# A change to a kernel

A Trainium2 kernel in Tile for eight cores. Each change is traced through the code before it is run; then its result is given, and at the end why.

## The inputs

From the reference program:

~~~python
kernel_name = 'mk_conv_seq_d2_conv_nchw64_a5f704'
~~~

The reference program's inputs, by name, type and shape, before any split over the cores:

~~~text
x: bfloat16 [8, 64, 64, 64]
L0_conv_wq: bfloat16 [64, 64]
L0_conv_bq: bfloat16 [64]
L0_conv_wk: bfloat16 [64, 64]
L0_conv_bk: bfloat16 [64]
L0_conv_wv: bfloat16 [64, 64]
L0_conv_bv: bfloat16 [64]
L1_conv_move1: bfloat16 [1, 64, 1, 1]
L1_conv_w1: bfloat16 [64, 64, 1, 1]
L1_conv_cb1: bfloat16 [64]
L1_conv_gamma1: bfloat16 [64]
L1_conv_beta1: bfloat16 [64]
L1_conv_rm1: bfloat16 [64]
L1_conv_rv1: bfloat16 [64]
L1_conv_move3: bfloat16 [1, 64, 1, 1]
L1_conv_w3: bfloat16 [64, 64, 3, 3]
L1_conv_cb3: bfloat16 [64]
L1_conv_gamma3: bfloat16 [64]
L1_conv_beta3: bfloat16 [64]
L1_conv_rm3: bfloat16 [64]
L1_conv_rv3: bfloat16 [64]
L1_conv_move5: bfloat16 [1, 64, 1, 1]
L1_conv_w5: bfloat16 [64, 64, 5, 5]
L1_conv_cb5: bfloat16 [64]
L1_conv_gamma5: bfloat16 [64]
L1_conv_beta5: bfloat16 [64]
L1_conv_rm5: bfloat16 [64]
L1_conv_rv5: bfloat16 [64]
L1_conv_gw: bfloat16 [64, 16]
L1_conv_gb: bfloat16 [64]
~~~

## The kernel

This version passes the check below.

~~~python
from concourse import mybir, bass, masks
from concourse.replica_groups import get_cc_xor_peer_info
F = mybir.ActivationFunctionType
A = mybir.AluOpType
AX = mybir.AxisListType
BF = mybir.dt.bfloat16
F32 = mybir.dt.float32
ET = mybir.EngineType
PADW = 68
BIG = 1e30
SEGS = [(0, 3, 3, 0)] + [(8 * g - 2, 8 * g + 2, 4, 256 * g - 64) for g in range(1, 7)] + [(54, 56, 2, 1728), (58, 61, 3, 1856)]
PIECES = [(0, 192, (0, 1)), (192, 256, (1, 2)), (448, 512, (2, 4)), (960, 768, (4, 7)), (1728, 320, (7, 9))]
QG = [(512 * i, 512) for i in range(7)] + [(3584, 256), (3840, 256)]
def input_shard_spec():
    return {"x": (("core_a", "core_b", "hbm"), None, None, None)}
def kernel(tc, ins, outs):
    nc = tc.nc
    with (
        tc.tile_pool(name="cst", bufs=1) as cst,
        tc.tile_pool(name="wk", bufs=2) as wk,
        tc.tile_pool(name="ex", bufs=8) as ex,
        tc.tile_pool(name="ps", bufs=3, space=bass.MemoryType.PSUM) as ps,
        tc.tile_pool(name="pa", bufs=1, space=bass.MemoryType.PSUM) as pa,
        tc.tile_pool(name="pm", bufs=1, space=bass.MemoryType.PSUM) as pm,
        tc.manual_schedule(engines={ET.PE, ET.Activation, ET.DVE}),
    ):
        def misc(name):
            return pm.tile([128, 512], F32, name=name, tag="misc")
        def psS():
            return ps.tile([128, 2, 512], F32, name="S", tag="S")
        mm = nc.tensor.matmul
        xr = ins["x"].rearrange("b c h w -> (b c) (h w)").rearrange("c (h t) -> h c t", h=2)
        X = cst.tile([128, 2048], BF, name="X")
        Wqk = cst.tile([64, 3, 64], BF, name="Wqk")
        nc.sync.dma_start(X[:, 0:1024], xr[:, :, 0:1024])
        nc.sync.dma_start(X[:, 1024:2048], xr[:, :, 1024:2048])
        nc.sync.dma_start(Wqk[:, 1, :], ins["L0_conv_wk"][:, :])
        nc.sync.dma_start(Wqk[:, 0, :], ins["L0_conv_wq"][:, :])
        idf = cst.tile([128, 128], F32, name="idf")
        masks.make_identity(nc, idf[:])
        nc.gpsimd.dma_start(Wqk[:, 2, :], ins["L0_conv_wv"][:, :])
        P = cst.tile([64, 32], BF, name="P")
        order = ["L0_conv_bq", "L0_conv_bv"]
        for n in ("cb", "gamma", "beta", "rm", "rv", "move"):
            order += [f"L1_conv_{n}{k}" for k in (1, 3, 5)]
        NT = {1: 1, 3: 9, 5: 25}
        WK = {k: cst.tile([64, 64, NT[k]], BF, name=f"WK{k}") for k in (1, 3, 5)}
        def ld_param(j):
            src = ins[order[j]]
            if len(src.shape) == 4:
                src = src.rearrange("a c h w -> (a h w c)")
            nc.sync.dma_start(P[:, j:j + 1], src[:, None])
        ld_param(0)
        for k in (5, 3, 1):
            nc.sync.dma_start(WK[k][:], ins[f"L1_conv_w{k}"].rearrange("o i a b -> o i (a b)"))
        for j in range(1, 20):
            ld_param(j)
        GD = cst.tile([64, 2, 64], BF, name="GD")
        nc.gpsimd.memset(GD[:], 0.0)
        for g in range(4):
            nc.sync.dma_start(P[g * 16:(g + 1) * 16, 20:21],
                              ins["L1_conv_gb"].rearrange("(j g) -> g j", g=4)[g, :, None])
        for g in range(4):
            for d in range(2):
                nc.sync.dma_start(GD[g * 16:(g + 1) * 16, d, g * 16:(g + 1) * 16], ins["L1_conv_gw"][g * 16:(g + 1) * 16, :])
        warm = cst.tile([128, 1], F32, name="warm")
        nc.vector.memset(warm[:], 0.0)
        nc.scalar.activation(warm[:], warm[:], F.Exp)
        wz = cst.tile([128, 512], BF, name="wz")
        nc.vector.memset(wz[:], 0.0)
        def warm_pe(n):
            mwz = psS()
            for _ in range(n):
                mm(mwz[:, 0, :], lhsT=wz[:, 0:128], rhs=wz[:], start=True, stop=True)
        warm_pe(8)
        AT = cst.tile([128, 2, 128], BF, name="AT")
        WV = cst.tile([128, 2, 64], BF, name="WV")
        g2 = cst.tile([128, 2], BF, name="g2")
        nc.vector.memset(AT[:], 0.0)
        nc.vector.memset(WV[:], 0.0)
        nc.vector.memset(g2[:], 0.0)
        id2 = cst.tile([128, 2, 128], BF, name="id2")
        nc.gpsimd.memset(id2[:], 0.0)
        idb = cst.tile([64, 64], BF, name="idb")
        idh = cst.tile([128, 128], BF, name="idh")
        onesr = cst.tile([1, 128], F32, name="onesr")
        nc.vector.memset(onesr[:], 1.0)
        V = cst.tile([128, 32, 65], BF, name="V")
        nc.gpsimd.memset(V[:, :, 64:65], 1.0)
        xs = cst.tile([128, 2], F32, name="xs")
        xm = cst.tile([128, 1], F32, name="xm")
        def xsum(q):
            xj = wk.tile([128, 1024], BF, name="xj")
            nc.vector.tensor_scalar(xj[:], X[:, q * 1024:(q + 1) * 1024], -1.0 / 4096.0, None, op0=A.mult, op1=A.add, accum_out=xs[:, q:q + 1])
        xsum(0)
        nc.vector.tensor_copy(idb[:], idf[0:64, 0:64])
        xsum(1)
        nc.vector.tensor_tensor(xm[:], xs[:, 0:1], xs[:, 1:2], op=A.add)
        mv = psS()
        for h in range(2):
            mm(mv[h * 64:h * 64 + 64, 0, 0:64], lhsT=Wqk[:, 2, :], rhs=idb[:], start=True, stop=True)
        mA = misc("mA")
        for h in range(2):
            mm(mA[h * 64:h * 64 + 64, 0:128], lhsT=Wqk[:, 0, :], rhs=Wqk[:, 1, :].unsqueeze(1).to_broadcast([64, 2, 64]), start=True, stop=True)
        AMf = cst.tile([128, 128], F32, name="AMf")
        nc.scalar.activation(AMf[:], mA[:, 0:128], F.Copy, scale=0.125)
        for h in range(2):
            nc.vector.tensor_scalar(AT[h * 64:h * 64 + 64, h, :], mA[h * 64:h * 64 + 64, 0:128], 0.125, None, op0=A.mult)
        for h in range(2):
            nc.vector.tensor_copy(WV[h * 64:h * 64 + 64, h, :], mv[h * 64:h * 64 + 64, 0, 0:64])
        warm_pe(2)
        tp0 = psS()
        mc = psS()
        mm(mc[:, 0, 0:1], lhsT=AMf[:], rhs=xm[:], start=True, stop=True)
        mm(tp0[:, 0, :], lhsT=AT[:, 0, :], rhs=X[:, 0:512], start=True, stop=True)
        c0 = cst.tile([128, 1], F32, name="c0")
        nc.vector.tensor_copy(c0[:], mc[:, 0, 0:1])
        T = cst.tile([128, 4096], BF, name="T")
        nc.scalar.activation(T[:, 0:512], tp0[:, 0, :], F.Identity, bias=c0[:])
        nc.vector.tensor_copy(idh[:], idf[:])
        warm_pe(2)
        def t_proj(i, n=2):
            tp = psS()
            for u in range(n):
                mm(tp[:, u, :], lhsT=AT[:, (i + u) // 4, :], rhs=X[:, ((i + u) % 4) * 512:((i + u) % 4) * 512 + 512], start=True, stop=True)
            nc.vector.tensor_scalar(T[:, i * 512:(i + n) * 512], tp[:, 0:n, :].rearrange("p u t -> p (u t)"), c0[:], None, op0=A.add)
        def v_proj(r):
            vp = psS()
            for b in range(8):
                j = r * 8 + b
                mm(vp[:, b // 4, (b % 4) * 128:(b % 4 + 1) * 128], lhsT=X[:, j * 128:(j + 1) * 128], rhs=WV[:].rearrange("p h c -> p (h c)"),
                   start=(b % 4 == 0), stop=(b % 4 == 3), skip_group_check=True)
            nc.vector.tensor_copy(V[:].rearrange("p (h j) c -> p j h c", h=2)[:, r * 8:r * 8 + 8, :, 0:64],
                                  vp[:].rearrange("p a (b h c) -> p (a b) h c", b=4, h=2))
        QD = cst.tile([128, 8], F32, name="QD")
        MV = cst.tile([128, 2], F32, name="MV")
        MB = cst.tile([128, 2], F32, name="MB")
        inv = cst.tile([64, 3], F32, name="inv")
        Q = cst.tile([64, 8], F32, name="Q")
        Pf = cst.tile([64, 21], F32, name="Pf")
        GW = cst.tile([128, 2, 4, 16], F32, name="GW")
        yc = cst.tile([128, 1], F32, name="yc")
        idf2 = cst.tile([64, 2, 64], F32, name="idf2")
        def pv(i):
            return Pf[:, 2 + 3 * i:5 + 3 * i]
        def params():
            for d in range(2):
                for h in range(2):
                    nc.gpsimd.tensor_copy(id2[h * 64:h * 64 + 64, h, d * 64:d * 64 + 64], idf[h * 64:h * 64 + 64, h * 64:h * 64 + 64])
                nc.gpsimd.tensor_copy(idf2[:, d, :], idf[0:64, 0:64])
            nc.gpsimd.tensor_copy(Pf[:], P[:, 0:21])
            hm = cst.tile([64, 3], F32, name="hm")
            nc.gpsimd.memset(hm[:], -0.5)
            t3 = cst.tile([64, 3], F32, name="t3")
            nc.gpsimd.tensor_scalar(t3[:], pv(4), 1e-5, None, op0=A.add)
            nc.gpsimd.tensor_tensor(inv[:], t3[:], hm[:], op=A.pow)
            nc.gpsimd.tensor_tensor(inv[:], inv[:], pv(1), op=A.mult)
            b3 = cst.tile([64, 3], F32, name="b3")
            nc.gpsimd.tensor_tensor(b3[:], pv(0), pv(3), op=A.subtract)
            nc.gpsimd.tensor_tensor(b3[:], b3[:], inv[:], op=A.mult)
            nc.gpsimd.tensor_tensor(b3[:], b3[:], pv(2), op=A.add)
            b1 = cst.tile([64, 1], F32, name="b1")
            nc.gpsimd.tensor_tensor(b1[:], b3[:, 0:1], b3[:, 1:2], op=A.add)
            nc.gpsimd.tensor_tensor(b1[:], b1[:], b3[:, 2:3], op=A.add)
            nc.gpsimd.tensor_scalar(Q[:, 0:1], b1[:], 0.5, None, op0=A.mult)
            nc.gpsimd.tensor_copy(Q[:, 1:4], pv(5))
            nc.gpsimd.tensor_scalar(Q[:, 4:5], Pf[:, 1:2], 2.0, None, op0=A.mult)
            nc.gpsimd.tensor_scalar(Q[:, 5:6], Pf[:, 20:21], 0.5, None, op0=A.mult)
        def params2():
            mq = misc("mq")
            mm(mq[:, 0:6], lhsT=idf2[:], rhs=Q[:, 0:6], start=True, stop=True)
            nc.vector.tensor_copy(QD[:, 0:6], mq[:, 0:6])
            nc.vector.tensor_copy(MV[0:64, 0:1], QD[0:64, 3:4])
            nc.vector.tensor_copy(MV[64:128, 0:1], QD[64:128, 2:3])
            nc.vector.tensor_copy(MV[0:64, 1:2], QD[0:64, 1:2])
            nc.vector.tensor_copy(MV[64:128, 1:2], QD[64:128, 3:4])
        def gate_w():
            mg = misc("mg")
            mm(mg[:, 0:64], lhsT=GD[:], rhs=idb[:], start=True, stop=True)
            for d in range(2):
                nc.vector.tensor_copy(GW[:, d, :, :], mg[:, 0:64].rearrange("p (j g) -> p g j", g=4))
        un = {}
        def un_g():
            mkq = misc("mkq")
            for h in range(2):
                mm(mkq[h * 64:h * 64 + 64, 0:1], lhsT=Wqk[:, 1, :], rhs=P[:, 0:1], start=True, stop=True)
            for h in range(2):
                nc.vector.scalar_tensor_tensor(g2[h * 64:h * 64 + 64, h:h + 1], c0[h * 64:h * 64 + 64, :], -8.0, mkq[h * 64:h * 64 + 64, 0:1], op0=A.mult, op1=A.add)
        def un_z():
            mz = misc("mz")
            for j in range(16):
                mm(mz[:, 2 * j:2 * j + 2], lhsT=X[:, j * 128:(j + 1) * 128], rhs=g2[:], start=(j == 0), stop=(j == 15), skip_group_check=True)
            z = cst.tile([128, 32], F32, name="z")
            nc.vector.tensor_copy(z[:], mz[:, 0:32])
            zm = cst.tile([128, 1], F32, name="zm")
            nc.vector.reduce_max(zm[:], z[:], axis=AX.X)
            un["z"], un["zm"] = z, zm
        def un_m():
            mzt = misc("mzt")
            mm(mzt[0:1, 0:128], lhsT=un["zm"][:], rhs=idf[:], start=True, stop=True)
            nzm = cst.tile([1, 1], F32, name="nzm")
            nc.vector.tensor_reduce(nzm[:], mzt[0:1, 0:128], axis=AX.X, op=A.max, negate=True)
            un["nzm"] = nzm
        def un_b():
            mzb = misc("mzb")
            mm(mzb[:, 0:1], lhsT=onesr[:], rhs=un["nzm"][:], start=True, stop=True)
            nzb = cst.tile([128, 1], F32, name="nzb")
            nc.vector.tensor_copy(nzb[:], mzb[:, 0:1])
            un["nzb"] = nzb
        def un_e():
            ez = cst.tile([128, 32], BF, name="ez")
            nc.scalar.activation(ez[:], un["z"][:], F.Exp, bias=un["nzb"][:])
            un["ez"] = ez
        def un_v():
            mu = misc("mu")
            for b in range(32):
                j, h = divmod(b, 2)
                mm(mu[0:1, 0:65], lhsT=un["ez"][:, b:b + 1], rhs=V[:, h * 16 + j, :], start=(b == 0), stop=(b == 31))
            ur = cst.tile([1, 2, 64], F32, name="ur")
            for d in range(2):
                nc.vector.tensor_copy(ur[:, d, :], mu[0:1, 0:64])
            us = cst.tile([1, 1], F32, name="us")
            nc.vector.reciprocal(us[:], mu[0:1, 64:65])
            un["ur"], un["us"] = ur, us
        def un_y():
            mub = misc("mub")
            mm(mub[:, 0:1], lhsT=un["ur"][:], rhs=un["us"][:], start=True, stop=True)
            nc.vector.tensor_tensor(yc[:], mub[:, 0:1], QD[:, 4:5], op=A.add)
            nc.vector.tensor_scalar(MB[:], MV[:], yc[:], None, op0=A.add)
        xq = cst.tile([128, 2048], BF, name="xq")
        tq = cst.tile([128, 2048], BF, name="tq")
        ind = cst.tile([128, 2], BF, name="ind")
        rc2 = cst.tile([128, 2], F32, name="rc2")
        flag = cst.tile([1, 1], mybir.dt.int32, name="flag")
        def sq_x():
            nc.gpsimd.memset(ind[:], 0.0)
            for h in range(2):
                nc.gpsimd.memset(ind[h * 64:h * 64 + 64, h:h + 1], 1.0)
            nc.gpsimd.tensor_tensor(xq[:], X[:], X[:], op=A.mult)
        def sq_t():
            for h in range(2):
                th = T[h * 64:h * 64 + 64, h * 2048:h * 2048 + 2048]
                nc.gpsimd.tensor_tensor(tq[h * 64:h * 64 + 64, :], th, th, op=A.mult)
        def rc_norm():
            mr = misc("mr")
            for u, src in enumerate((xq, tq)):
                for j in range(16):
                    mm(mr[:, u * 32 + 2 * j:u * 32 + 2 * j + 2], lhsT=src[:, j * 128:(j + 1) * 128], rhs=ind[:],
                       start=(u == 0 and j == 0), stop=(u == 1 and j == 15), skip_group_check=True)
            nc.vector.reduce_max(rc2[:], mr[:, 0:64].rearrange("p (u j) -> p u j", u=2), axis=AX.X)
        def rc_flag():
            mr = misc("mr2")
            for u in range(2):
                mm(mr[0:1, u * 128:(u + 1) * 128], lhsT=rc2[:, u:u + 1], rhs=idf[:], start=(u == 0), stop=(u == 1), skip_group_check=True)
            r2 = cst.tile([1, 2], F32, name="r2")
            nc.vector.reduce_max(r2[:], mr[0:1, 0:256].rearrange("p (u j) -> p u j", u=2), axis=AX.X)
            nc.vector.tensor_tensor(r2[:, 0:1], r2[:, 0:1], r2[:, 1:2], op=A.mult)
            nc.vector.tensor_scalar(r2[:, 0:1], r2[:, 0:1], 3600.0, 0.0, op0=A.is_le, op1=A.is_equal)
            nc.vector.tensor_copy(flag[:], r2[:, 0:1])
        taps = []
        for dy in range(3):
            for dx in range(3):
                taps.append((0, dy, dx, (5, dy * 5 + dx), (3, dy * 3 + dx)))
        for dy, dx in [(0, 3), (1, 3), (2, 3), (3, 0), (3, 2), (4, 0), (4, 2)]:
            taps.append((1, dy, dx, (5, dy * 5 + dx), (5, dy * 5 + dx + 1)))
        taps.append((2, 2, 2, (1, 0), (5, 24)))
        taps.append((1, 3, 4, (5, 19), None))
        sc = cst.tile([64, 3], F32, name="sc")
        nmean = cst.tile([64, 3], F32, name="nmean")
        WS = cst.tile([64, 18, 2, 64], BF, name="WS")
        WC = cst.tile([128, 18, 64], BF, name="WC")
        SG = {}
        def w_abs(ki, k):
            nc.vector.tensor_reduce(sc[:, ki:ki + 1], WK[k][:].rearrange("o i t -> o (i t)"), axis=AX.X, op=A.add, apply_absolute_value=True)
        def w_mean(ki, k):
            SG[k] = cst.tile([64, 64, NT[k]], BF, name=f"SG{k}")
            nc.vector.tensor_scalar(SG[k][:].rearrange("o i t -> o (i t)"), WK[k][:].rearrange("o i t -> o (i t)"), -1.0 / (64 * NT[k]), None,
                                    op0=A.mult, op1=A.add, accum_out=nmean[:, ki:ki + 1])
        def w_sign(ki, k):
            zz = cst.tile([64, 64 * NT[k]], BF, name=f"Zw{k}")
            nc.vector.tensor_scalar(zz[:], WK[k][:].rearrange("o i t -> o (i t)"), nmean[:, ki:ki + 1], BIG, op0=A.add, op1=A.mult)
            nc.vector.tensor_scalar(SG[k][:].rearrange("o i t -> o (i t)"), zz[:], 1.0, -1.0, op0=A.min, op1=A.max)
        def w_scale():
            for ki, k in enumerate((1, 3, 5)):
                sgf = SG[k][:].rearrange("o i t -> o (i t)")
                nc.vector.scalar_tensor_tensor(sc[:, ki:ki + 1], sc[:, ki:ki + 1], 0.5 / (64 * NT[k]), inv[:, ki:ki + 1], op0=A.mult, op1=A.mult)
                nc.vector.tensor_scalar(sgf, sgf, sc[:, ki:ki + 1], None, op0=A.mult)
        def w_asm(lo, hi, eng):
            for s in range(lo, hi):
                for d, t in enumerate(taps[s][3:]):
                    if t is not None:
                        eng.tensor_copy(WS[:, s, d, :], SG[t[0]][:, :, t[1]])
                    else:
                        eng.memset(WS[:, s, d, :], 0.0)
        def w_prep(s0, n):
            mw = psS()[:].rearrange("p a c -> p (a c)")
            for s in range(n):
                mm(mw[:, s * 64:(s + 1) * 64], lhsT=WS[:, s0 + s, :, :], rhs=idb[:], start=(s % 8 == 0), stop=(s % 8 == 7 or s == n - 1), skip_group_check=True)
            nc.vector.tensor_copy(WC[:, s0:s0 + n, :], mw[:, 0:n * 64].rearrange("p (s c) -> p s c", s=n))
        B = []
        offs = [((2, 2), (1, 1)), ((2, 2), (2, 1)), ((2, 2), (0, 0))]
        for q in range(3):
            t = cst.tile([128, PADW, PADW], BF, name=f"B{q}")
            nc.gpsimd.memset(t[:], 0.0)
            B.append(t)
        Yc = cst.tile([128, 2048], F32, name="Yc")
        SC = cst.tile([128, 2048], F32, name="SC")
        acc = cst.tile([128, 9], F32, name="acc")
        def norm(qi, av, direct=False):
            q0, qn = QG[qi]
            nb = qn // 128
            O = av[:, 0:nb * 65].rearrange("p (b c) -> p b c", b=nb)
            if not direct:
                Os = wk.tile([128, 4, 65], F32, name="O")
                nc.vector.tensor_copy(Os[:, 0:nb, :], O)
                O = Os[:, 0:nb, :]
            rc = wk.tile([128, 4], F32, name="rc")
            nc.vector.reciprocal(rc[:, 0:nb], O[:, :, 64])
            On = wk.tile([128, 4, 64], F32, name="On")
            nc.vector.tensor_tensor(On[:, 0:nb, :], O[:, :, 0:64], rc[:, 0:nb].unsqueeze(2).to_broadcast([128, nb, 64]), op=A.mult)
            H = wk.tile([128, 2, 4, 2, 64], BF, name="H")
            dup = On[:, 0:nb, :].unsqueeze(2).to_broadcast([128, nb, 2, 64])
            nc.vector.tensor_copy(H[:, 0, 0:nb, :, :], dup)
            nc.vector.tensor_tensor(H[:, 1, 0:nb, :, :], dup, H[:, 0, 0:nb, :, :], op=A.subtract)
            return H
        def y_init(qi, ys):
            q0, qn = QG[qi]
            h, t0 = divmod(q0, 2048)
            for t in ys:
                mm(t[:, 0:qn], lhsT=id2[:, h, :], rhs=X[:, t0:t0 + qn], start=True, stop=False, skip_group_check=True)
        def transp(qi, H, y0=None):
            q0, qn = QG[qi]
            nb = qn // 128
            ys = y0 or [misc("yp")]
            yp = ys[0]
            if y0 is None:
                y_init(qi, ys)
            for t in ys[::-1]:
                for b in range(nb):
                    for e in range(2):
                        mm(t[:, b * 128:(b + 1) * 128], lhsT=H[:, e, b, :, :], rhs=idh[:], start=False, stop=(b == nb - 1 and e == 1), skip_group_check=True)
            Yd = wk.tile([128, 512], F32, name="Yd")
            r0, nr = q0 // 64, qn // 64
            Z = wk.tile([128, 2, 512], BF, name="Z")
            def bmap(q, d):
                oy, ox = offs[q][d]
                return B[q][d * 64:d * 64 + 64, oy + r0:oy + r0 + nr, ox:ox + 64]
            def sgn(q, d, z):
                nc.vector.tensor_scalar(bmap(q, d), Z[d * 64:d * 64 + 64, z, 0:qn].rearrange("p (r c) -> p r c", c=64), 1.0, -1.0, op0=A.min, op1=A.max)
            def sgn_act(q, d, z):
                nc.scalar.activation(bmap(q, d), ys[1][d * 64:d * 64 + 64, 0:qn].rearrange("p (r c) -> p r c", c=64), F.Sign, bias=MB[d * 64:d * 64 + 64, z:z + 1])
            if y0:
                sgn_act(0, 1, 0)
                sgn_act(1, 1, 1)
                sgn_act(2, 1, 1)
                sgn_act(2, 0, 1)
                nc.vector.tensor_scalar(Z[:, 0, 0:qn], yp[:, 0:qn], MB[:, 0:1], BIG, op0=A.add, op1=A.mult)
                sgn(0, 0, 0)
                sgn(1, 0, 0)
                nc.vector.tensor_scalar(Yd[:, 0:qn], yp[:, 0:qn], yc[:], None, op0=A.add)
            else:
                nc.vector.tensor_scalar(Yd[:, 0:qn], yp[:, 0:qn], yc[:], None, op0=A.add)
                for q in range(2):
                    nc.vector.tensor_scalar(Z[:, q, 0:qn], Yd[:, 0:qn], MV[:, q:q + 1], BIG, op0=A.add, op1=A.mult)
                for q, d, z in ((0, 0, 0), (0, 1, 0), (1, 0, 0), (1, 1, 1), (2, 0, 1), (2, 1, 1)):
                    sgn(q, d, z)
            for (ra, rb, n, col) in SEGS:
                for d, rr in enumerate((ra, rb)):
                    lo, hi = max(r0, rr), min(r0 + nr, rr + n)
                    if lo < hi:
                        nc.gpsimd.tensor_copy(Yc[d * 64:d * 64 + 64, col + (lo - rr) * 64:col + (hi - rr) * 64],
                                              Yd[d * 64:d * 64 + 64, (lo - r0) * 64:(hi - r0) * 64])
        cvp = {}
        def conv(k, lo, hi):
            ra, rb, n, col = SEGS[k]
            w = n * 64
            if lo == 0:
                cvp[k] = misc("cv")
            for s in range(lo, hi):
                q, dy, dx, _, _ = taps[s]
                for d, rr in enumerate((ra, rb)):
                    mm(cvp[k][d * 64:d * 64 + 64, 0:w], lhsT=WC[:, s, :], rhs=B[q][:, rr + dy:rr + dy + n, dx:dx + 64],
                       start=(s == 0), stop=(s == 17), skip_group_check=True)
            if hi == 18:
                nc.vector.tensor_scalar(SC[:, col:col + w], cvp[k][:, 0:w], QD[:, 0:1], None, op0=A.add, op1=A.add, accum_out=acc[:, k:k + 1])
                nc.gpsimd.tensor_tensor(Yc[:, col:col + w], Yc[:, col:col + w], SC[:, col:col + w], op=A.add)
        tiles = []
        for qi, (q0, qn) in enumerate(QG):
            per = 512 // qn
            for jj in range(16 // per):
                tiles.append((qi, [jj * per + u for u in range(per)], jj == 0, jj == 16 // per - 1))
        avs, Es, Ons = {}, {}, {}
        def do_s(t, nm=None):
            qi, js, _, _ = tiles[t]
            q0, qn = QG[qi]
            S = psS()
            for u, j in enumerate(js):
                for h in range(2):
                    mm(S[:, h, u * qn:(u + 1) * qn], lhsT=X[h * 64:h * 64 + 64, j * 128:(j + 1) * 128], rhs=T[h * 64:h * 64 + 64, q0:q0 + qn],
                       start=(u == 0), stop=(u == len(js) - 1 and nm is None), skip_group_check=True)
            if nm is not None:
                for h in range(2):
                    for u in range(len(js)):
                        mm(S[:, h, u * qn:(u + 1) * qn], lhsT=nm[1][:], rhs=nm[0][:, q0:q0 + qn], start=False, stop=(u == len(js) - 1), skip_group_check=True)
            E = ex.tile([128, 2, 512], BF, name="E", tag="E")
            nc.scalar.activation(E[:], S[:], F.Exp)
            Es[t] = E
        def do_av(t):
            qi, js, first, last = tiles[t]
            q0, qn = QG[qi]
            nb = qn // 128
            E = Es.pop(t)
            if first:
                avs[qi] = pa.tile([128, 512], F32, name="av", tag="av")
            for h in range(2):
                for u, j in enumerate(js):
                    for b in range(nb):
                        mm(avs[qi][:, b * 65:(b + 1) * 65], lhsT=E[:, h, u * qn + b * 128:u * qn + (b + 1) * 128], rhs=V[:, h * 16 + j, :],
                           start=(first and h == 0 and u == 0 and b == 0), stop=(last and h == 1 and u == len(js) - 1 and b == nb - 1), skip_group_check=True)
            if last:
                Ons[qi] = norm(qi, avs[qi], direct=(qi == 8))
        def safe_attention():
            nmc = cst.tile([128, 32], F32, name="nmc")
            nmr = cst.tile([1, 4096], BF, name="nmr")
            ones = cst.tile([1, 128], BF, name="ones")
            nc.vector.memset(ones[:], 1.0)
            for b in range(32):
                m4 = wk.tile([128, 4], F32, name="m4")
                for j in range(4):
                    S = psS()
                    for h in range(2):
                        mm(S[:, h, :], lhsT=T[h * 64:h * 64 + 64, b * 128:(b + 1) * 128], rhs=X[h * 64:h * 64 + 64, j * 512:(j + 1) * 512], start=True, stop=True)
                    nc.vector.reduce_max(m4[:, j:j + 1], S[:].rearrange("p a c -> p (a c)"), axis=AX.X)
                nc.vector.tensor_reduce(nmc[:, b:b + 1], m4[:], axis=AX.X, op=A.max, negate=True)
            for b in range(0, 32, 4):
                mt = misc("mt")
                for u in range(4):
                    mm(mt[0:1, u * 128:(u + 1) * 128], lhsT=nmc[:, b + u:b + u + 1], rhs=idf[:], start=(u == 0), stop=(u == 3), skip_group_check=True)
                nc.vector.tensor_copy(nmr[:, b * 128:(b + 4) * 128], mt[0:1, :])
            for t, (qi, _, _, last) in enumerate(tiles):
                do_s(t, (nmr, ones))
                do_av(t)
                if last:
                    transp(qi, Ons[qi])
            for k in range(9):
                conv(k, 0, 18)
        bg = {}
        def at(p, f, *a):
            bg.setdefault(p, []).append((f, a))
        at(2, un_g)
        at(3, t_proj, 1)
        at(4, un_z)
        at(4, w_abs, 2, 5)
        at(5, w_mean, 2, 5)
        at(6, un_m)
        at(6, w_sign, 2, 5)
        at(7, un_b)
        at(7, t_proj, 3)
        at(7, params)
        at(8, un_e)
        at(8, w_abs, 1, 3)
        at(8, w_mean, 1, 3)
        at(9, w_sign, 1, 3)
        at(9, w_abs, 0, 1)
        at(9, w_mean, 0, 1)
        at(9, w_sign, 0, 1)
        at(10, un_v)
        at(10, w_scale)
        at(10, w_asm, 9, 18, nc.gpsimd)
        at(11, params2)
        at(11, t_proj, 5)
        at(11, w_asm, 0, 9, nc.vector)
        at(12, un_y)
        at(14, w_prep, 0, 16)
        at(15, w_prep, 16, 2)
        at(15, gate_w)
        at(16, lambda: transp(0, Ons[0]))
        at(18, conv, 0, 0, 9)
        at(19, conv, 0, 9, 18)
        at(20, lambda: transp(1, Ons[1]))
        at(21, t_proj, 7, 1)
        at(8, sq_x)
        at(22, sq_t)
        at(26.5, rc_norm)
        at(34.5, rc_flag)
        for u in range(3):
            at(22 + 2 * u, conv, 1, 6 * u, 6 * u + 6)
        for g in range(2, 7):
            at(8 * g + (10 if g == 6 else 11), lambda g=g: transp(g, Ons[g]))
            for u in range(3):
                at(59.5 + u if g == 6 else 8 * g + 13 + 2 * u, conv, g, 6 * u, 6 * u + 6)
        at(62, lambda: transp(7, Ons[7]))
        nav = 0
        for p in range(64):
            do_s(2 * p)
            do_s(2 * p + 1)
            if p < 2:
                v_proj(p)
            for f, a in bg.get(p, ()):
                f(*a)
            upto = 2 * p - 2 if p < 56 else 2 * p
            while nav < upto:
                do_av(nav)
                nav += 1
            for f, a in bg.get(p + 0.5, ()):
                f(*a)
        do_av(126)
        do_av(127)
        y8 = [psS()[:, 0, :], psS()[:, 0, :]]
        y_init(8, y8)
        conv(7, 0, 18)
        gs = cst.tile([128, 2], F32, name="gs")
        nc.vector.reduce_sum(gs[:, 0:1], acc[:, 0:8], axis=AX.X)
        gwf = GW[:].rearrange("p d g j -> p (d g j)")
        transp(8, Ons[8], y8)
        warm_pe(2)
        mgt = psS()[:, 0, :]
        mm(mgt[:, 0:1], lhsT=gwf, rhs=gs[:, 0:1], start=True, stop=False)
        conv(8, 0, 18)
        rv = nc.values_load(flag[0:1, 0:1], engines=[ET.PE, ET.Activation, ET.DVE, ET.Pool], min_val=0, max_val=1)
        with tc.If(rv > 0):
            safe_attention()
            nc.vector.reduce_sum(gs[:, 0:1], acc[:, 0:8], axis=AX.X)
            mm(mgt[:, 0:1], lhsT=gwf, rhs=gs[:, 0:1], start=True, stop=False)
        mm(mgt[:, 0:1], lhsT=gwf, rhs=acc[:, 8:9], start=False, stop=True)
        gt = cst.tile([128, 1], F32, name="gt")
        nc.scalar.activation(gt[:], mgt[:, 0:1], F.Tanh, bias=QD[:, 5:6], scale=1.0 / 4096.0)
        mine = cst.tile([128, 2048], BF, name="mine")
        every = cst.tile([128, 8, 2048], BF, name="every")
        for c, n, _ in PIECES:
            nc.vector.scalar_tensor_tensor(mine[:, c:c + n], SC[:, c:c + n], gt[:], Yc[:, c:c + n], op0=A.mult, op1=A.add)
        out = outs[0].rearrange("b c h w -> c b (h w)")
        def store(k, b0, src, engs):
            nb = src.shape[1]
            lo, hi = PIECES[k][2]
            for i in range(lo, hi):
                ra, rb, n, col = SEGS[i]
                for d, rr in enumerate((ra, rb)):
                    engs[d].dma_start(out[:, b0:b0 + nb, rr * 64:(rr + n) * 64], src[d * 64:d * 64 + 64, :, col:col + n * 64])
        def store_own():
            engs = [nc.sync, nc.scalar, nc.gpsimd, nc.gpsimd, nc.sync, nc.scalar] + [nc.gpsimd] * 6
            for lo, hi in ((0, 1), (1, 2), (2, 4), (4, 7), (7, 8), (8, 9)):
                for d in range(2):
                    rr, n, col = SEGS[lo][d], SEGS[lo][2], SEGS[lo][3]
                    k = hi - lo
                    dst, src = out[:, 0, rr * 64:(rr + n) * 64], mine[d * 64:d * 64 + 64, col:col + k * n * 64]
                    if k > 1:
                        dst = out[:, 0, rr * 64:rr * 64 + (2 * k - 1) * 256 + (1 - d) * 256].rearrange("c (g t) -> c g t", t=256)[:, 0:2 * k - 1:2, :]
                        src = src.rearrange("c (g t) -> c g t", t=256)
                    engs.pop(0).dma_start(dst, src)
        with tc.collective(replica_groups=[list(range(8))], shared_outs=[every[:]], sems=5) as cc:
            for arm in tc.SwitchCoreId([ET.Pool, ET.SP, ET.Activation], n=128):
                r = arm.logical % 8
                if r == 0:
                    cc.wait_entry_barrier(synchronizes=[every[:]])
                    store_own()
                    for k, (c, n, _) in enumerate(PIECES):
                        tot = 0
                        for q in range(1, 8):
                            tot += bin(get_cc_xor_peer_info(arm.logical + q, q).peer_dma_mask).count("1")
                        cc.wait_inc(cc.sems[k], tot, acquire=[every[:, :, c:c + n]])
                        store(k, 1, every[:, 1:8, :], (nc.sync, nc.scalar))
                else:
                    peer = get_cc_xor_peer_info(arm.logical, r)
                    for k, (c, n, _) in enumerate(PIECES):
                        cc.remote_dma(every[:, r, c:c + n], mine[:, c:c + n], remote_sem=cc.sems[k], pid=peer.peer_pid,
                                      routing_id=peer.peer_routing_id, dma_engine_mask=peer.peer_dma_mask)
~~~

## The check

Each version is built for the chip and then run in the instruction-level simulator with its race detector on. The run must end, and the outputs must be finite and agree with the reference within bounds. A version can fail by a data race, a semaphore race, a deadlock, NaN or inf, wrong values, a read of memory that it has not written, or a refusal by the build. The simulator fills memory that was never written with NaN and refuses most reads of bytes that still belong to an earlier tile. Tile gives a tile its slot at its first write; tiles of one tag take their slots in the order in which the code first writes them, while other ready work may be reordered; a deadlock over slots is found when the kernel is built.

## Change 1, to the kernel above

~~~diff
--- before.py
+++ after.py
@@ -307,8 +307,8 @@
         SC = cst.tile([128, 2048], F32, name="SC")
         acc = cst.tile([128, 9], F32, name="acc")
         def norm(qi, av, direct=False):
-            q0, qn = QG[qi]
-            nb = qn // 128
+            return norm_h(av, QG[qi][1] // 128, direct)
+        def norm_h(av, nb, direct=False):
             O = av[:, 0:nb * 65].rearrange("p (b c) -> p b c", b=nb)
             if not direct:
                 Os = wk.tile([128, 4, 65], F32, name="O")
@@ -390,18 +390,14 @@
             for jj in range(16 // per):
                 tiles.append((qi, [jj * per + u for u in range(per)], jj == 0, jj == 16 // per - 1))
         avs, Es, Ons = {}, {}, {}
-        def do_s(t, nm=None):
+        def do_s(t):
             qi, js, _, _ = tiles[t]
             q0, qn = QG[qi]
             S = psS()
             for u, j in enumerate(js):
                 for h in range(2):
                     mm(S[:, h, u * qn:(u + 1) * qn], lhsT=X[h * 64:h * 64 + 64, j * 128:(j + 1) * 128], rhs=T[h * 64:h * 64 + 64, q0:q0 + qn],
-                       start=(u == 0), stop=(u == len(js) - 1 and nm is None), skip_group_check=True)
-            if nm is not None:
-                for h in range(2):
-                    for u in range(len(js)):
-                        mm(S[:, h, u * qn:(u + 1) * qn], lhsT=nm[1][:], rhs=nm[0][:, q0:q0 + qn], start=False, stop=(u == len(js) - 1), skip_group_check=True)
+                       start=(u == 0), stop=(u == len(js) - 1), skip_group_check=True)
             E = ex.tile([128, 2, 512], BF, name="E", tag="E")
             nc.scalar.activation(E[:], S[:], F.Exp)
             Es[t] = E
@@ -420,30 +416,77 @@
             if last:
                 Ons[qi] = norm(qi, avs[qi], direct=(qi == 8))
         def safe_attention():
-            nmc = cst.tile([128, 32], F32, name="nmc")
-            nmr = cst.tile([1, 4096], BF, name="nmr")
+            Yf = cst.tile([128, 4096], F32, name="Yf")
             ones = cst.tile([1, 128], BF, name="ones")
             nc.vector.memset(ones[:], 1.0)
-            for b in range(32):
+            with tc.For_i(0, 2, 1) as h, tc.For_i(0, 16, 1) as i:
+                qs = bass.ds(h * 2048 + i * 128, 128)
+                Tq = wk.tile([128, 128], BF, name="Tq")
+                nc.gpsimd.tensor_copy(Tq[:], T[:, qs])
+                Xq = wk.tile([128, 128], BF, name="Xq")
+                nc.gpsimd.tensor_copy(Xq[:], X[:, bass.ds(i * 128, 128)])
+                Iq = wk.tile([128, 128], BF, name="Iq")
+                nc.gpsimd.tensor_copy(Iq[:], id2[:, bass.ds(h, 1), :].rearrange("p a c -> p (a c)"))
                 m4 = wk.tile([128, 4], F32, name="m4")
                 for j in range(4):
                     S = psS()
-                    for h in range(2):
-                        mm(S[:, h, :], lhsT=T[h * 64:h * 64 + 64, b * 128:(b + 1) * 128], rhs=X[h * 64:h * 64 + 64, j * 512:(j + 1) * 512], start=True, stop=True)
+                    for d in range(2):
+                        mm(S[:, d, :], lhsT=Tq[d * 64:d * 64 + 64, :], rhs=X[d * 64:d * 64 + 64, j * 512:(j + 1) * 512], start=True, stop=True)
                     nc.vector.reduce_max(m4[:, j:j + 1], S[:].rearrange("p a c -> p (a c)"), axis=AX.X)
-                nc.vector.tensor_reduce(nmc[:, b:b + 1], m4[:], axis=AX.X, op=A.max, negate=True)
-            for b in range(0, 32, 4):
+                nmc = wk.tile([128, 1], F32, name="nmc")
+                nc.vector.tensor_reduce(nmc[:], m4[:], axis=AX.X, op=A.max, negate=True)
                 mt = misc("mt")
-                for u in range(4):
-                    mm(mt[0:1, u * 128:(u + 1) * 128], lhsT=nmc[:, b + u:b + u + 1], rhs=idf[:], start=(u == 0), stop=(u == 3), skip_group_check=True)
-                nc.vector.tensor_copy(nmr[:, b * 128:(b + 4) * 128], mt[0:1, :])
-            for t, (qi, _, _, last) in enumerate(tiles):
-                do_s(t, (nmr, ones))
-                do_av(t)
-                if last:
-                    transp(qi, Ons[qi])
-            for k in range(9):
+                mm(mt[0:1, 0:128], lhsT=nmc[:], rhs=idf[:], start=True, stop=True)
+                nmr = wk.tile([1, 4, 128], BF, name="nmr")
+                nc.vector.tensor_copy(nmr[:], mt[0:1, 0:128].unsqueeze(1).to_broadcast([1, 4, 128]))
+                av = misc("av2")
+                for c in range(4):
+                    S = psS()
+                    for u in range(4):
+                        for d in range(2):
+                            mm(S[:, d, u * 128:(u + 1) * 128], lhsT=X[d * 64:d * 64 + 64, (4 * c + u) * 128:(4 * c + u + 1) * 128],
+                               rhs=Tq[d * 64:d * 64 + 64, :], start=(u == 0), stop=False, skip_group_check=True)
+                    for d in range(2):
+                        mm(S[:, d, :], lhsT=ones[:], rhs=nmr[:].rearrange("p a c -> p (a c)"), start=False, stop=True, skip_group_check=True)
+                    E = ex.tile([128, 2, 512], BF, name="E", tag="E")
+                    nc.scalar.activation(E[:], S[:], F.Exp)
+                    for d in range(2):
+                        for u in range(4):
+                            mm(av[:, 0:65], lhsT=E[:, d, u * 128:(u + 1) * 128], rhs=V[:, d * 16 + 4 * c + u, :],
+                               start=(c == 0 and d == 0 and u == 0), stop=(c == 3 and d == 1 and u == 3), skip_group_check=True)
+                H = norm_h(av, 1)
+                yp = misc("yp")
+                mm(yp[:, 0:128], lhsT=Iq[:], rhs=Xq[:], start=True, stop=False, skip_group_check=True)
+                for e in range(2):
+                    mm(yp[:, 0:128], lhsT=H[:, e, 0, :, :], rhs=idh[:], start=False, stop=(e == 1), skip_group_check=True)
+                nc.vector.tensor_scalar(Yf[:, qs], yp[:, 0:128], yc[:], None, op0=A.add)
+                Z = wk.tile([128, 2, 512], BF, name="Z")
+                for q in range(2):
+                    nc.vector.tensor_scalar(Z[:, q, 0:128], yp[:, 0:128], MB[:, q:q + 1], BIG, op0=A.add, op1=A.mult)
+                for q, d, z in ((0, 0, 0), (0, 1, 0), (1, 0, 0), (1, 1, 1), (2, 0, 1), (2, 1, 1)):
+                    oy, ox = offs[q][d]
+                    nc.vector.tensor_scalar(B[q][d * 64:d * 64 + 64, bass.ds(h * 32 + i * 2 + oy, 2), ox:ox + 64],
+                                            Z[d * 64:d * 64 + 64, z, 0:128].rearrange("p (r c) -> p r c", c=64), 1.0, -1.0, op0=A.min, op1=A.max)
+            for ra, rb, n, col in SEGS:
+                for d, rr in enumerate((ra, rb)):
+                    nc.gpsimd.tensor_copy(Yc[d * 64:d * 64 + 64, col:col + n * 64], Yf[d * 64:d * 64 + 64, rr * 64:(rr + n) * 64])
+            for k in (0, 7, 8):
                 conv(k, 0, 18)
+            with tc.For_i(0, 6, 1) as g:
+                Bw = []
+                for q in range(3):
+                    w = wk.tile([128, 12, PADW], BF, name=f"Bw{q}", bufs=1)
+                    nc.gpsimd.tensor_copy(w[:], B[q][:, bass.ds(g * 8 + 6, 12), :])
+                    Bw.append(w)
+                cv = misc("cv")
+                for s_ in range(18):
+                    q, dy, dx, _, _ = taps[s_]
+                    for d in range(2):
+                        mm(cv[d * 64:d * 64 + 64, 0:256], lhsT=WC[:, s_, :], rhs=Bw[q][:, 4 * d + dy:4 * d + dy + 4, dx:dx + 64],
+                           start=(s_ == 0), stop=(s_ == 17), skip_group_check=True)
+                cs = bass.ds(g * 256 + 192, 256)
+                nc.vector.tensor_scalar(SC[:, cs], cv[:, 0:256], QD[:, 0:1], None, op0=A.add, op1=A.add, accum_out=acc[:, bass.ds(g + 1, 1)])
+                nc.gpsimd.tensor_tensor(Yc[:, cs], Yc[:, cs], SC[:, cs], op=A.add)
         bg = {}
         def at(p, f, *a):
             bg.setdefault(p, []).append((f, a))
@@ -481,8 +524,8 @@
         at(21, t_proj, 7, 1)
         at(8, sq_x)
         at(22, sq_t)
-        at(26.5, rc_norm)
-        at(34.5, rc_flag)
+        at(34.5, rc_norm)
+        at(42.5, rc_flag)
         for u in range(3):
             at(22 + 2 * u, conv, 1, 6 * u, 6 * u + 6)
         for g in range(2, 7):
@@ -512,12 +555,12 @@
         gs = cst.tile([128, 2], F32, name="gs")
         nc.vector.reduce_sum(gs[:, 0:1], acc[:, 0:8], axis=AX.X)
         gwf = GW[:].rearrange("p d g j -> p (d g j)")
+        rv = nc.values_load(flag[0:1, 0:1])
         transp(8, Ons[8], y8)
         warm_pe(2)
-        mgt = psS()[:, 0, :]
+        mgt = pa.tile([128, 512], F32, name="mgt", tag="av")
         mm(mgt[:, 0:1], lhsT=gwf, rhs=gs[:, 0:1], start=True, stop=False)
         conv(8, 0, 18)
-        rv = nc.values_load(flag[0:1, 0:1], engines=[ET.PE, ET.Activation, ET.DVE, ET.Pool], min_val=0, max_val=1)
         with tc.If(rv > 0):
             safe_attention()
             nc.vector.reduce_sum(gs[:, 0:1], acc[:, 0:8], axis=AX.X)
~~~

### Trace

1. Hunks in order.
- `norm` becomes a wrapper over `norm_h(av, nb, direct)`; wk tags O, rc, On and H are unchanged.
- `do_s` loses `nm` and the bias matmuls; it touches the S tiles and their stop flags.
- `safe_attention` is rewritten. Two nested `For_i` loops hold dynamic slices of T, X, id2, Yf and B; a third `For_i` covers conv segments 1 to 6. New SBUF: Yf, Tq, Xq, Iq, nmr (wk), nmc (wk), Bw0 to Bw2. PSUM tags: S, misc.
- `rc_norm` moves from 26.5 to 34.5, `rc_flag` from 34.5 to 42.5; both take misc.
- `values_load` moves before `transp(8)` and loses its engine list and bounds. `mgt` moves from tag S to `pa` tag "av".

2. `norm` and `do_s`. `norm_h(av, QG[qi][1] // 128, direct)` gives nb 4 for qi 0 to 6 and nb 2 for 7 and 8, as the old expressions did. q0 was unused in `norm`. In `do_s`, `stop=(u == len(js) - 1)` equals the old value when nm is None. The remaining callers are `do_s(2 * p)` and `do_s(2 * p + 1)`, so no missing argument arises.

3. Does the moved `rc_norm` meet an open misc group? misc has one slot.
- conv(2) pieces run at 29, 31 and 33; transp(3) is at 35. The slot is free for `mr` at 34.5, with conv(2)'s SC read written before it.
- conv(3) pieces run at 37, 39 and 41; transp(4) is at 43. `mr2` at 42.5 fits.
- Inputs: `sq_t` at 22 follows `t_proj(7, 1)` at 21, so T is complete; `sq_x` is at 8.
Keys 34.5 and 42.5 are met by `bg.get(p + 0.5, ())`. No slot cycle forms.

4. The register load. flag is written by `nc.vector.tensor_copy(flag[:], r2[:, 0:1])` at 42.5, ahead of the load in program order, so Tile tracks write before read. With no list, the engine set falls to the default. The If body now contains loops whose back edge is an all-engine barrier, so a four-engine list would leave SP outside; dropping the list is consistent with that need. The default itself is not printed. rv is used only as `rv > 0`, so it indexes nothing and the lost bounds touch no address.

5. `mgt` in the "av" slot. The last earlier tile there is avs[8]. Its readers are the reciprocal and the multiply in `norm_h` with direct=True, issued within `do_av(127)`. `mgt` is first written after `warm_pe(2)`, later in every stream, so the PE wait is satisfiable. Does anything in the If claim "av"? The new code uses `misc("av2")`, so mgt's bank is private. On a chip, the If's start=True matmul rewrites column 0, and the acc[:, 8:9] matmul adds to it with the bit set. On the untaken path the outer start=True matmul serves the same role. On the untaken path this closes cleanly, and S gains back a slot.

6. Query loop, first trip h=0, i=0: qs is columns 0 to 127. Middle h=1, i=0: 2048 to 2175. Last h=1, i=15: 2048+1920=3968 to 4095, inside T's and Yf's 4096. Xq columns end at 2047. Iq takes id2[:, h, :], the same operand as `y_init`. The PE sees only static tiles; dynamic reads are GpSimd copies from SBUF, which that engine may access.

7. Maximum pass. Each S bank d gets one 128x512 matmul with start=True, and `reduce_max` covers both. m4 is filled for j=0 to 3 before the negated reduce. `mt[0:1, 0:128]` is the transpose of nmc through idf; nmr receives four copies, a [1,512] row matching columns u*128.

8. Exponent pass. For c=0, bank d: u=0 starts and clears the bank bits, u=1 to 3 find clear bits and overwrite, then the ones matmul with start=False adds over all 512 columns. Skill rule: without first_mm it adds where set and overwrites where clear, so this is sound. V index runs d*16+4c+u, from 0 to 16+12+3=31. The av group starts at c=d=u=0 and stops at 3,1,3, with no other misc tile written between. E has eight slots and each is consumed in the same c.

9. Could misc deadlock in the loop? mt is read by the nmr copy before av2's first write; av2 is read by the O copy in `norm_h(av, 1)` before yp's first write; yp is read by Yf and Z operations before the next trip's mt. Every release precedes the next claim in program order. Closed.

10. Writes to B: first row h*32+i*2+oy; last 32+30+2=64, two rows, so 65 at most, under 68. Row base equals q0/64. Z[:, q, 0:128] is written before each of the six signs reads it. MB is MV+yc, so Z equals the former (yp+yc)+MV up to rounding. Yf is covered by 32 trips before Yc reads it, so no unwritten bytes remain.

11. Conv loop: segment g+1 has ra=8(g+1)-2=8g+6, rb=8g+10, col=256g+192. Rows needed are 8g+6 to 8g+10+4+4-1=8g+17, exactly 12. Last g=5: rows 46 to 57; columns 1472 to 1727, meeting segment 7's 1728. acc index runs 1 to 6; conv(0), (7) and (8) fill 0, 7 and 8. Yc is overwritten from Yf first, so SC is not added twice.

12. Do Bw0 to Bw2 share one single-buffer slot through the variable `w`? The passing code's B tiles share variable `t` in a bufs=1 pool and all stay live, so explicit names separate tags. No cycle.

13. Space, roughly: cst about 150 KB with Yf's 16,384 bytes, wk about 29 KB with Bw's 4,896, ex 16,384. That is about 195,300 bytes against about 208 KiB (212,992), as the Trainium skill's SBUF page gives. The gap is about 17 KB, well over 5 KiB. PSUM is still 6+1+1 banks.

14. Operand legality: bf16 matmuls stay bf16 pairs, fp32 pairs stay fp32; VectorE reads one PSUM input per instruction; no GpSimd operand is in PSUM. The dynamic `accum_out=acc[:, bass.ds(g + 1, 1)]` is an SBUF fp32 column at a 4-byte multiple, which meets the alignment rule.

15. No fault follows from the printed lines. The riskiest access is mgt held in the "av" bank across the If and its loops; `av = misc("av2")` keeps that bank untouched. The residual doubt is the builder's treatment of the defaults in `values_load` and of a dynamic accumulator column. The forecast is a pass.

Verdict before the run: it passes the check (chance of passing: 77 in 100).

### Result

The version passed the check.

## Why change 1 passed

A near version deadlocked:

~~~text
concourse.bass_interp.DeadlockException: Deadlock detected!
Tile S_2930 (needed by I-2899, BassTileLoopBlock from kernel.py::422) is waiting for a slot of tag 'S' (without tag= or offset=, a tile's tag is its name) of pool 'ps' (bufs=3); only 1 of that tag's slots is held (by S_2854), but this control-flow block can't start until as many are free as its body uses.
If the tiles on a line above must be live at the same time, raise bufs= for their tag or give some of them another tag.
Core 0, ins I-3060, InstTensorCopy from kernel.py::472 deadlocked waiting for instruction I-3050, InstTensorScalarPtr from kernel.py::462 to complete in instruction I-3060
[cut]
~~~

From that version to this one:

~~~diff
--- before.py
+++ after.py
@@ -440,5 +440,5 @@
                 nmr = wk.tile([1, 4, 128], BF, name="nmr")
                 nc.vector.tensor_copy(nmr[:], mt[0:1, 0:128].unsqueeze(1).to_broadcast([1, 4, 128]))
-                av = pa.tile([128, 512], F32, name="av", tag="av")
+                av = misc("av2")
                 for c in range(4):
                     S = psS()
@@ -559,5 +559,5 @@
         transp(8, Ons[8], y8)
         warm_pe(2)
-        mgt = psS()[:, 0, :]
+        mgt = pa.tile([128, 512], F32, name="mgt", tag="av")
         mm(mgt[:, 0:1], lhsT=gwf, rhs=gs[:, 0:1], start=True, stop=False)
         conv(8, 0, 18)
~~~

The change could most easily have broken on PSUM slots around `with tc.If(rv > 0):`. `mgt` is opened before that block by a matmul with `stop=False` and read after it by the Tanh, so its slot stays held across the block. The rule comes from the message: a control-flow block "can't start until as many are free as its body uses".

In the near version `mgt = psS()[:, 0, :]` held one of the three S slots. The message says "only 1 of that tag's slots is held", yet the loop block still waited, because the unrolled-in-Python calls `for j in range(4)` and `for c in range(4)` make the body use the whole tag. The message names the holder only as S_2854, since every `psS()` tile is named S; `mgt` is the only tile of that tag opened before the block and still used after it, and moving it off the tag ends the deadlock. The held slot is released only after the If, so the wait never ends.

Here `mgt = pa.tile([128, 512], F32, name="mgt", tag="av")` leaves all three S slots free at entry. The single `av` slot is then occupied by `mgt`, so the body must not use that tag; `av = misc("av2")` keeps it out. misc is free at entry, since nothing held across the block uses it, and inside the body mt, av2 and yp succeed one another in program order.

On a chip. No chip run of this version is shown, and a pass in the simulator leaves that open.

The trace in hindsight. The forecast was right. Step 5 decided it: it saw that `mgt` holds the `av` bank across the If, that `misc("av2")` avoids that tag, and that S gains a slot. It did not state that a loop block needs free slots for its whole body before it starts, which is why that slot matters; step 9 checked only program order within misc. The pass settles the doubts left in step 15 about `values_load` defaults and the dynamic accumulator column as far as the check goes. Step 4 leaned on the default engine set, which is not printed.

To carry over. When straight-line code inside an If becomes a loop, compare, for each pool tag the loop body uses, the slots free at its entry with the slots the body uses, counting tiles held open across the block.
